# GIN edge sweep reworked: edge attributes pre-transposed on the host, four-deep gather buffers, shared scratch for the capped window table, and a semaphore clear after the constants stage

A Trainium2 kernel in raw Bass, reviewed for correctness before it was run.

## The reference

~~~python
import numpy as np
import jax
import jax.numpy as jnp
def _softmax(x, axis=-1):
    return jax.nn.softmax(x, axis=axis)
def _gelu(x):
    return jax.nn.gelu(x, approximate=True)
def _silu(x):
    return jax.nn.silu(x)
def _sigmoid(x):
    return jax.nn.sigmoid(x)
def _layernorm(x, axis=-1, eps=1e-05):
    m = jnp.mean(x, axis=axis, keepdims=True)
    v = jnp.var(x, axis=axis, keepdims=True)
    return (x - m) / jnp.sqrt(v + eps)
def _scatter_add(tgt, idx, src, axis=0):
    return tgt.at[idx].add(src)
def _segment_sum(src, seg, n):
    return jax.ops.segment_sum(src, seg, n)
kernel_name = 'mk_gnn_preln_d2_gnn_r8_34df1c'
def setup_inputs(seed: int=0):
    np.random.seed(seed)
    _w = jnp.asarray
    def _rec_inputs():
        import jax
        import jax.numpy as jnp
        _gk = jax.random.key(seed)
        x = -0.0003713 + 1 * jax.random.normal(jax.random.fold_in(_gk, 1), (12500, 128), jnp.float32)
        src = jax.random.randint(jax.random.fold_in(_gk, 2), (200000,), 0, 12500, jnp.int32)
        dst = jnp.minimum((12500 * jax.random.uniform(jax.random.fold_in(_gk, 3), (200000,)) ** 2.0).astype(jnp.int32), 99999)
        _o = jnp.argsort(dst, stable=True)
        src = src[_o]
        dst = dst[_o]
        edge_attr_128 = 0.00013283 + 1.0001 * jax.random.normal(jax.random.fold_in(_gk, 12), (200000, 128), jnp.float32)
        edge_weight1 = jax.random.uniform(jax.random.fold_in(_gk, 14), (200000, 1), jnp.float32, 0.0, 0.999998)
        return (x, src, dst, edge_attr_128, edge_weight1)
    x, src, dst, edge_attr_128, edge_weight1 = _rec_inputs()
    def _L0_gnn_setup():
        import jax, jax.numpy as jnp
        import numpy as np
        N_NODES = 12500
        N_EDGES = 200000
        D = 128
        key = jax.random.key(seed)
        ks = jax.random.split(key, 6)
        feat = jax.random.normal(ks[0], (N_NODES, D), dtype=jnp.float32)
        src = jax.random.randint(ks[1], (N_EDGES,), 0, N_NODES, dtype=jnp.int32)
        dst = jax.random.randint(ks[2], (N_EDGES,), 0, N_NODES, dtype=jnp.int32)
        eps = jnp.zeros((1,), dtype=jnp.float32)
        scale = 1.0 / np.sqrt(D)
        W1 = jax.random.normal(ks[3], (D, D), dtype=jnp.float32) * scale
        b1 = jnp.zeros((D,), dtype=jnp.float32)
        W2 = jax.random.normal(ks[4], (D, D), dtype=jnp.float32) * scale
        b2 = jnp.zeros((D,), dtype=jnp.float32)
        return {'feat': feat, 'src': src, 'dst': dst, 'eps': eps, 'W1': W1, 'b1': b1, 'W2': W2, 'b2': b2}
    _L0_gnn_all = _L0_gnn_setup()
    _L0_gnn_in = {k: v for k, v in _L0_gnn_all.items() if k in ('eps', 'W1', 'b1', 'W2', 'b2')}
    del _L0_gnn_all
    def _L1_gnn_setup():
        import jax, jax.numpy as jnp
        import numpy as np
        N_NODES = 12500
        N_EDGES = 75000
        D = 128
        DE = 128
        EPS_LN = 1e-05
        EPS_SM = 1e-16
        key = jax.random.key(seed)
        ks = jax.random.split(key, 12)
        x = jax.random.normal(ks[0], (N_NODES, D), jnp.float32)
        edge_index = jax.random.randint(ks[1], (2, N_EDGES), 0, N_NODES, dtype=jnp.int64)
        edge_type = jax.random.uniform(ks[2], (N_EDGES, 1), jnp.float32)
        edge_vector = jax.random.normal(ks[3], (N_EDGES, DE), jnp.float32)
        s_t = 1.0 / np.sqrt(D + DE)
        s = 1.0 / np.sqrt(D)
        Wt = jax.random.normal(ks[4], (D + DE, D), jnp.float32) * s_t
        bt = jnp.zeros((D,), jnp.float32)
        Wq = jax.random.normal(ks[5], (D, D), jnp.float32) * s
        bq = jnp.zeros((D,), jnp.float32)
        Wk = jax.random.normal(ks[6], (D, D), jnp.float32) * s
        bk = jnp.zeros((D,), jnp.float32)
        Wv = jax.random.normal(ks[7], (D, D), jnp.float32) * s
        bv = jnp.zeros((D,), jnp.float32)
        gamma = jnp.ones((D,), jnp.float32)
        beta = jnp.zeros((D,), jnp.float32)
        return {'x': x, 'edge_index': edge_index, 'edge_type': edge_type, 'edge_vector': edge_vector, 'gamma': gamma, 'beta': beta, 'Wt': Wt, 'bt': bt, 'Wq': Wq, 'bq': bq, 'Wk': Wk, 'bk': bk, 'Wv': Wv, 'bv': bv}
    _L1_gnn_all = _L1_gnn_setup()
    _L1_gnn_in = {k: v for k, v in _L1_gnn_all.items() if k in ('gamma', 'beta', 'Wt', 'bt', 'Wq', 'bq', 'Wk', 'bk', 'Wv', 'bv')}
    del _L1_gnn_all
    return {'x': x, 'src': src, 'dst': dst, 'edge_attr_128': edge_attr_128, 'edge_weight1': edge_weight1, 'L0_gnn_eps': _L0_gnn_in['eps'], 'L0_gnn_W1': _L0_gnn_in['W1'], 'L0_gnn_b1': _L0_gnn_in['b1'], 'L0_gnn_W2': _L0_gnn_in['W2'], 'L0_gnn_b2': _L0_gnn_in['b2'], 'L1_gnn_gamma': _L1_gnn_in['gamma'], 'L1_gnn_beta': _L1_gnn_in['beta'], 'L1_gnn_Wt': _L1_gnn_in['Wt'], 'L1_gnn_bt': _L1_gnn_in['bt'], 'L1_gnn_Wq': _L1_gnn_in['Wq'], 'L1_gnn_bq': _L1_gnn_in['bq'], 'L1_gnn_Wk': _L1_gnn_in['Wk'], 'L1_gnn_bk': _L1_gnn_in['bk'], 'L1_gnn_Wv': _L1_gnn_in['Wv'], 'L1_gnn_bv': _L1_gnn_in['bv']}
def reference(x, src, dst, edge_attr_128, edge_weight1, L0_gnn_eps, L0_gnn_W1, L0_gnn_b1, L0_gnn_W2, L0_gnn_b2, L1_gnn_gamma, L1_gnn_beta, L1_gnn_Wt, L1_gnn_bt, L1_gnn_Wq, L1_gnn_bq, L1_gnn_Wk, L1_gnn_bk, L1_gnn_Wv, L1_gnn_bv):
    import jax
    import jax.numpy as jnp
    def _L0_gnn_ref(feat, src, dst, eps, W1, b1, W2, b2):
        import jax, jax.numpy as jnp
        import numpy as np
        N_NODES = 12500
        N_EDGES = 200000
        D = 128
        msgs = feat[src]
        neigh = jax.ops.segment_sum(msgs, dst, num_segments=N_NODES)
        rst = (1.0 + eps[0]) * feat + neigh
        h = jax.nn.relu(rst @ W1 + b1)
        h = h @ W2 + b2
        return jax.nn.relu(h)
    def _L1_gnn_ref(x, edge_index, edge_type, edge_vector, gamma, beta, Wt, bt, Wq, bq, Wk, bk, Wv, bv):
        import jax, jax.numpy as jnp
        import numpy as np
        N_NODES = 12500
        N_EDGES = 75000
        D = 128
        DE = 128
        EPS_LN = 1e-05
        EPS_SM = 1e-16
        d_sqrt = jnp.sqrt(jnp.asarray(D, x.dtype))
        residual = x
        mu = jnp.mean(x, axis=-1, keepdims=True)
        var = jnp.var(x, axis=-1, keepdims=True)
        h = (x - mu) / jnp.sqrt(var + EPS_LN) * gamma + beta
        src, dst = (edge_index[0], edge_index[1])
        x_j = h[src]
        x_i = h[dst]
        t = jax.nn.gelu(jnp.concatenate([x_j, edge_vector], axis=1) @ Wt + bt, approximate=False)
        q = x_i @ Wq + bq
        k = t @ Wk + bk
        attn = jnp.sum(k * q, axis=-1, keepdims=True)
        attn = attn * edge_type / d_sqrt
        m = jax.ops.segment_max(attn, dst, num_segments=N_NODES)
        e = jnp.exp(attn - m[dst])
        s = jax.ops.segment_sum(e, dst, num_segments=N_NODES)
        a = e / (s[dst] + EPS_SM)
        msg = a * (t @ Wv + bv)
        aggr = jax.ops.segment_sum(msg, dst, num_segments=N_NODES)
        return residual + jax.nn.gelu(aggr, approximate=False)
    edge_index = jnp.stack([src, dst])
    h = jnp.maximum(_layernorm(x, axis=-1), 0.0)
    x = x + _L0_gnn_ref(h, src, dst, L0_gnn_eps, L0_gnn_W1, L0_gnn_b1, L0_gnn_W2, L0_gnn_b2)
    h = jnp.maximum(_layernorm(x, axis=-1), 0.0)
    x = x + _L1_gnn_ref(h, edge_index, edge_weight1, edge_attr_128, L1_gnn_gamma, L1_gnn_beta, L1_gnn_Wt, L1_gnn_bt, L1_gnn_Wq, L1_gnn_bq, L1_gnn_Wk, L1_gnn_bk, L1_gnn_Wv, L1_gnn_bv)
    return x
_drawn_inputs = setup_inputs
def setup_inputs(seed=0):
    import zlib
    import numpy as np
    out = dict(_drawn_inputs(seed))
    spreads = {'L0_gnn_b1': (0.0, 0.8),
     'L0_gnn_b2': (0.0, 0.609),
     'L1_gnn_gamma': (1.0, 0.6),
     'L1_gnn_beta': (0.0, 0.8),
     'L1_gnn_bt': (0.0, 0.8),
     'L1_gnn_bq': (0.0, 0.8),
     'L1_gnn_bk': (0.0, 2.0),
     'L1_gnn_bv': (0.0, 0.8)}
    factors = {'edge_attr_128': 4.338, 'edge_weight1': 8.0, 'L1_gnn_Wq': 8.0, 'L1_gnn_Wk': 8.0}
    for name, (base, spread) in spreads.items():
        noise = np.random.default_rng([zlib.crc32(name.encode()), seed]).standard_normal(out[name].shape)
        drawn = base * np.exp(spread * noise) if base else spread * noise
        out[name] = jnp.asarray(drawn.astype(out[name].dtype))
    for name, factor in factors.items():
        out[name] = (out[name] * factor).astype(out[name].dtype)
    return out
~~~

## The kernel before

This version passed the check below.

Parts that the change does not touch are left out, as marked.

~~~python
from contextlib import ExitStack
import numpy as np
import concourse.bass as bass
from concourse import mybir
from concourse.alu_op_type import AluOpType as ALU
F32 = mybir.dt.float32
I32 = mybir.dt.int32
BF16 = mybir.dt.bfloat16
ACT = mybir.ActivationFunctionType
AX = mybir.AxisListType
P = 128
D = 128
N = 12500
E = 200000
WIN = 40
SUB = 2
BLOCK = P * SUB
BPC = 8
CHUNK = BPC * BLOCK
COLS = BPC * SUB
NCH = -(-E // CHUNK)
NBLK = NCH * BPC
QUADS = COLS // 4
CW = BPC * WIN
SPAN = 264
BIG = 1e30
FAR = 1e38
TILES = -(-(N + WIN) // P)
NP = TILES * P
PARTS = 4
WIDE = 96
QSPAN = SPAN - WIN + WIDE
NW = -(-(N + QSPAN) // P) * P
GT = 7
GROUPS = TILES // GT
GN = GT * P
HALF = GN // 2
PB = 112
KB = NBLK // PB
LN_EPS = 1e-5
SM_EPS = 1e-16
PEEL = 4
TAIL = E - (NCH - 1) * CHUNK
TAIL_BLOCKS = TAIL // BLOCK
TAIL_PARTS = (TAIL - TAIL_BLOCKS * BLOCK) // SUB
assert TILES % (2 * GT) == 0 and NBLK % PB == 0 and NCH % 4 == 2 and TAIL % SUB == 0 and HALF <= 512
def wait(eng, sem, value):
    if isinstance(value, int) and value <= 0:
        return
    eng.wait_ge(sem, value)
class Chunk:
    def __init__(self, base, n):
        self.j, self.k = n % 2, n % 4
        self.c = n if base is None else 4 * base + n
# ... lines 55 to 68 left out
def over_stages(eng, step):
    def at(base, n):
        step(*(Chunk(base, n - k) if base is not None or 0 <= n - k < NCH else None for k in range(4)))
    for n in range(PEEL):
# ... lines 73 to 80 left out
def build_gnn(nc, a):
    with ExitStack() as ctx:
        def sb(name, shape, dt=F32):
            return ctx.enter_context(nc.sbuf_tensor(name, shape, dt))
        h0 = nc.dram_tensor("h0_rows", [NP, D], F32, kind="Internal").ap()
        res = nc.dram_tensor("residual_rows", [NP, D], F32, kind="Internal").ap()
        arow = nc.dram_tensor("source_rows", [NP, D], F32, kind="Internal").ap()
        qk = nc.dram_tensor("qk_cols", [D, NW], F32, kind="Internal").ap()
        ck = nc.dram_tensor("qk_bias_cols", [1, NW], F32, kind="Internal").ap()
        fades = nc.dram_tensor("fades", [2, SPAN], F32, kind="Internal").ap()
        ew = nc.dram_tensor("edge_products", [NCH, P, COLS * D], F32, kind="Internal").ap()
        first = nc.dram_tensor("first_starts", [1, NBLK + NCH], F32, kind="Internal").ap()
        g = {
            "acc": sb("acc", [P, NW]),
            "ident": sb("ident", [P, P]),
            "ones": sb("ones", [P, P]),
            "iota": sb("iota", [P, WIN]),
            "dst": sb("dst", [P, NBLK, SUB]),
            "rel": sb("rel", [P, NBLK, SUB]),
            "start": sb("start", [1, NBLK + NCH]),
            "capped": sb("capped", [1, NBLK + NCH]),
            "base": sb("base", [1, NBLK + NCH], I32),
            "offset": sb("offset", [1, NBLK], I32),
            "span": sb("span", [1, 1], I32),
            "eps1": sb("eps1", [P, 1]),
            "spare": sb("spare", [1, 1]),
        }
# ... lines 108 to 113 left out
        with nc.sbuf_tensor("rows", [33, NW], F32) as rows:
# ... lines 115 to 117 left out
class Stage:
    def __init__(self, nc, ctx, name):
        self.nc, self.ctx, self.name, self.sems = nc, ctx, name, []
    def sb(self, name, shape, dt=F32):
        return self.ctx.enter_context(self.nc.sbuf_tensor(f"{self.name}_{name}", shape, dt))
    def two(self, name, shape, dt=F32):
        return [self.sb(f"{name}{j}", shape, dt) for j in range(2)]
    def ps(self, name, shape=(P, 512)):
        return self.ctx.enter_context(self.nc.psum_tensor(f"{self.name}_{name}", list(shape), F32))
    def sem(self, name):
        s = self.ctx.enter_context(self.nc.semaphore(f"{self.name}_{name}"))
        self.sems.append(s)
        return s
    def sem2(self, name):
        return [self.sem(f"{name}_{j}") for j in range(2)]
    def clear(self, gathers=False):
        self.nc.all_engine_barrier()
        if gathers:
# ... lines 136 to 140 left out
def constants(nc, a, g):
    with ExitStack() as ctx:
        st = Stage(nc, ctx, "constants")
        iota_i = st.sb("iota_i", [P, WIN], I32)
        zeroed, identity_ready, iota_ready = st.sem("zeroed"), st.sem("identity_ready"), st.sem("iota_ready")
        eps_in, ones_ready, float_ready = st.sem("eps_in"), st.sem("ones_ready"), st.sem("float_ready")
        block = ctx.enter_context(nc.Block())
        @block.sync
        def _(sp):
            sp.dma_start(g["eps1"][:, :], a["eps"].to_broadcast([P, 1])).then_inc(eps_in, 16)
        @block.gpsimd
        def _(gp):
            gp.memset(g["ident"][:, :], 0.0).then_inc(zeroed, 1)
            gp.iota(iota_i[:, :], pattern=[[1, WIN]], base=0, channel_multiplier=0).then_inc(iota_ready, 1)
            gp.wait_ge(zeroed, 1)
            gp.affine_select(out=g["ident"][:, :], in_=g["ident"][:, :], compare_op=ALU.not_equal, fill=1.0,
                             base=0, pattern=[[-1, P]], channel_multiplier=1).then_inc(identity_ready, 1)
            gp.wait_ge(identity_ready, 1)
        @block.vector
        def _(v):
            v.memset(g["ones"][:, :], 1.0).then_inc(ones_ready, 1)
            v.wait_ge(iota_ready, 1)
            v.tensor_copy(g["iota"][:, :], iota_i[:, :]).then_inc(float_ready, 1)
            v.wait_ge(eps_in, 16)
            v.tensor_scalar(g["eps1"][:, :], g["eps1"][:, :], 1.0, None, ALU.add).then_inc(float_ready, 1)
            v.wait_ge(float_ready, 2)
            v.wait_ge(ones_ready, 1)
NORM_STEPS = ("stats", "held", "means", "var", "std", "rstd", "shift")
def norm_steps(st, name):
    return {**{k: st.sem(f"{name}_{k}") for k in NORM_STEPS}, "spare": st.sb(name + "_spare", [1, 1])}
def norm_moments(v, x, m, s, G):
    for t in range(GT):
        v.bn_stats(m["stats"][:, t, :], x[:, t, :]).then_inc(s["stats"], 1)
    wait(v, s["stats"], (G + 1) * GT)
    wait(v, s["held"], G)
    v.tensor_tensor(s["spare"][:, :], m["eps"][0:1, 0:1], m["eps"][0:1, 0:1], ALU.mult).then_inc(s["held"], 1)
    for t in range(GT):
        v.bn_aggr(m["mv"][:, t, :], m["stats"][:, t, :]).then_inc(s["means"], 1)
    wait(v, s["means"], (G + 1) * GT)
    v.tensor_scalar(m["var"][:, :], m["mv"][:, :, 1], LN_EPS, None, ALU.add).then_inc(s["var"], 1)
def norm_root(act, m, s, G):
    wait(act, s["var"], G + 1)
# ... lines 183 to 190 left out
def norm_buffers(st, g):
    return [{"stats": st.sb(f"stats{u}", [P, GT, 6]), "mv": st.sb(f"mv{u}", [P, GT, 2]), "eps": g["eps1"],
             **{k: st.sb(f"{k}{u}", [P, GT]) for k in ("var", "std", "rstd", "shift")}} for u in range(2)]
def node_norm(nc, a, g, h0):
    with ExitStack() as ctx:
        st = Stage(nc, ctx, "node_norm")
# ... lines 197 to 234 left out
        def _(act):
# ... lines 236 to 244 left out
            def keep(G, i, u):
# ... lines 246 to 248 left out
                act.activation(g["acc"][:, bass.ds(G * GN, GN)], hT[u][:, 0:GN], ACT.Copy,
                               scale=g["eps1"][:, 0:1]).then_inc(acc_ready, 1)
            def both(i, first):
                for f in (root, scale, keep):
# ... lines 253 to 261 left out
        def _(pe):
            def step(G, i, u):
                wait(pe, h_ready, (G + 1) * GT)
                wait(pe, acc_ready, G - 1)
                for t in range(GT):
                    mm = pe.transpose(hT[u][:, t * P:(t + 1) * P], h[u][:, t, :], g["ident"][:, :])
                mm.then_inc(hT_ready, 1)
            pairs(pe, step)
def edge_tables(nc, a, g, first):
    with ExitStack() as ctx:
# ... lines 272 to 288 left out
        def _(sp):
            sp.dma_start(by_block[:, :, :], a["dst_blocks"].rearrange("(k p) e -> p k e", p=PB)).then_inc(blocks_in, 16)
            sp.dma_start(by_edge[:, :, :], a["dst_cols"].rearrange("p (b s) -> p b s", s=SUB)).then_inc(dst_in, 16)
            sp.wait_ge(start_ready, 2)
# ... lines 293 to 295 left out
        def _(v):
            v.wait_ge(blocks_in, 16)
            v.tensor_reduce(low[:, :], by_block[:, :, :], AX.X, ALU.min).then_inc(low_ready, 1)
            v.tensor_reduce(high[:, :], by_block[:, :, :], AX.X, ALU.max).then_inc(high_ready, 1)
            v.wait_ge(dst_in, 16)
# ... lines 301 to 303 left out
            for half in range(2):
                at, n = 4 * PB * half, min(KB - 4 * half, 4) * PB
                v.tensor_copy(low_row[0:1, at:at + n], low_ps[0:1, 512 * half:512 * half + n]).then_inc(copied, 1)
                v.tensor_copy(high_row[0:1, at:at + n], high_ps[0:1, 512 * half:512 * half + n]).then_inc(copied, 1)
            v.wait_ge(copied, 4)
            v.tensor_reduce(chunk_low[:, :], by_chunk(low_row[:, :]), AX.X, ALU.min).then_inc(chunks_ready, 1)
            v.wait_ge(chunks_ready, 1)
            v.tensor_scalar(latest[:, :], chunk_low[:, :], float(SPAN - WIN), None, ALU.add).then_inc(latest_ready, 1)
            v.tensor_copy(start[0:1, NBLK:NBLK + NCH], chunk_low[:, :]).then_inc(start_ready, 1)
            v.wait_ge(latest_ready, 1)
            v.tensor_tensor(by_chunk(start[0:1, 0:NBLK]), by_chunk(low_row[:, :]),
                            latest[:, :].unsqueeze(2).to_broadcast([1, NCH, BPC]), ALU.min).then_inc(start_ready, 1)
            v.wait_ge(start_ready, 2)
            v.tensor_tensor(wide[:, :], high_row[:, :], start[0:1, 0:NBLK], ALU.subtract).then_inc(tables_ready, 1)
            v.wait_ge(tables_ready, 2)
            v.tensor_reduce(g["span"][0:1, 0:1], wide[:, :], AX.X, ALU.max).then_inc(tables_ready, 1)
            v.wait_ge(tables_ready, 3)
        @block.tensor
        def _(pe):
            def turn(column, out, ready, turned):
                pe.wait_ge(ready, 1)
                for k in range(KB):
                    at = 512 * (k // 4) + PB * (k % 4)
                    mm = pe.matmul(out[0:1, at:at + PB], column[:, k:k + 1], g["ident"][0:PB, 0:PB], start=True, stop=True)
                mm.then_inc(turned, 1)
            turn(low, low_ps, low_ready, low_turned)
            turn(high, high_ps, high_ready, high_turned)
def next_windows(nc, g, st, s):
    bank = s["bank"]
    half = NBLK // 2
    with nc.Block() as block:
        @block.vector
        def _(v):
            v.tensor_scalar(g["capped"][:, :], g["start"][:, :], float(N), None, ALU.min).then_inc(s["capped"], 1)
            v.wait_ge(s["capped"], 1)
            v.tensor_copy(g["base"][:, :], g["capped"][:, :]).then_inc(s["tables"], 1)
            v.tensor_tensor(g["offset"][:, :].rearrange("p (c b) -> p c b", b=BPC),
                            g["capped"][0:1, 0:NBLK].rearrange("p (c b) -> p c b", b=BPC),
                            g["capped"][0:1, NBLK:NBLK + NCH].unsqueeze(2).to_broadcast([1, NCH, BPC]),
                            ALU.subtract).then_inc(s["tables"], 1)
            v.tensor_scalar(g["start"][:, :], g["start"][:, :], float(WIN), None, ALU.add).then_inc(s["tables"], 1)
            v.wait_ge(s["spread"], 2)
            for k in range(2):
                v.tensor_tensor(g["rel"][:, k * half:(k + 1) * half, :], g["dst"][:, k * half:(k + 1) * half, :],
                                bank[k][:, 0:half].unsqueeze(2).to_broadcast([P, half, SUB]),
                                ALU.subtract).then_inc(s["tables"], 1)
            v.wait_ge(s["tables"], 5)
        @block.tensor
        def _(pe):
            pe.wait_ge(s["capped"], 1)
            for k in range(2):
                pe.matmul(bank[k][:, 0:half], g["ones"][0:1, :], g["capped"][0:1, k * half:(k + 1) * half],
                          start=True, stop=True).then_inc(s["spread"], 1)
def onehot_op(v, g, out, c, op=ALU.is_equal):
    rel = g["rel"][:, bass.ds(c * BPC, BPC), :].rearrange("p b s -> p (b s)")
    return v.tensor_tensor(out[:, :, :], g["iota"][:, :].unsqueeze(1).to_broadcast([P, COLS, WIN]),
                           rel.unsqueeze(2).to_broadcast([P, COLS, WIN]), op)
def load_bases(eng, regs, g, c):
# ... lines 362 to 368 left out
def inside(eng, reg):
    return eng.snap(reg, min_val=0, max_val=SPAN - WIN)
def hold(gp, g, held, c):
    wait(gp, held, c)
    gp.tensor_tensor(g["spare"][0:1, 0:1], g["ones"][0:1, 0:1], g["ones"][0:1, 0:1], ALU.mult).then_inc(held, 1)
def gather_chunk(gp, idx, rows, out, done, op=ALU.bypass, cols=range(COLS)):
    for k in cols:
        gp.indirect_dma_start(out=out[:, k, :], out_offset=None, in_=rows[:, :], compute_op=op,
                              in_offset=bass.IndirectOffsetOnAxis(ap=idx[:, k:k + 1], axis=0)).then_inc(done, 16)
def gin_sweeps(nc, a, g, h0, ew, first, span):
    with ExitStack() as ctx:
        st = Stage(nc, ctx, "gin")
        wt = st.sb("wt_edge", [P, D])
        idx = st.two("idx", [P, COLS], I32)
        hs = st.two("hs", [P, COLS, D])
        hot = st.two("hot", [P, COLS, WIN])
        ev, ews = st.two("ev", [P, COLS, D]), st.two("ews", [P, COLS, D])
        evT = st.two("evT", [P, 512])
        sums = [st.ps(f"sums{j}") for j in range(2)]
        evT_ps = [st.ps(f"evT_ps{j}") for j in range(2)]
        ew_ps = [st.ps(f"ew_ps{j}") for j in range(2)]
        bank = [st.ps(f"wbank{j}") for j in range(2)]
        w = {"bank": bank, "capped": st.sem("w_capped"), "tables": st.sem("w_tables"), "spread": st.sem("w_spread")}
        setup, held = st.sem("setup"), st.sem("held")
        idx_in, gathered, ev_in, ew_out = st.sem2("idx_in"), st.sem2("gathered"), st.sem2("ev_in"), st.sem2("ew_out")
        hot_ready, sums_ready, added = st.sem("hot_ready"), st.sem("sums_ready"), st.sem("added")
        turned, evT_sb, product, ew_sb = st.sem("turned"), st.sem("evT_sb"), st.sem("product"), st.sem("ew_sb")
        src = a["src_chunks"]
        dve_regs = [nc.vector.alloc_register(f"gin_win{b}") for b in range(BPC)]
        with nc.Block() as block:
            @block.sync
            def _(sp):
                sp.dma_start(wt[:, :], a["Wt"][D:2 * D, :]).then_inc(setup, 16)
                sp.dma_start(g["start"][:, :], first).then_inc(setup, 16)
                sp.wait_ge(setup, 32)
        with nc.Fori(0, span + 1, WIN):
            st.clear(gathers=True)
            next_windows(nc, g, st, w)
            with nc.Block() as block:
                @block.sync
                def _(sp):
                    def step(f, bk):
                        if not f:
                            return
                        c, h, j = f.c, f.h, f.j
                        wait(sp, gathered[j], 16 * COLS * h)
                        sp.dma_start(idx[j][:, :], src[bass.ds(c, 1)].rearrange("a p k -> p (a k)")).then_inc(idx_in[j], 16)
                        wait(sp, turned, QUADS * (c - 1))
                        if not f.last:
                            sp.dma_start(ev[j][:, :, :].rearrange("p (b s) d -> p b s d", s=SUB),
                                         a["edge_attr"][bass.ds(c * CHUNK, CHUNK), :].rearrange(
                                             "(b p s) d -> p b s d", p=P, s=SUB)).then_inc(ev_in[j], 16)
                            return
                        full = a["edge_attr"][c * CHUNK:c * CHUNK + TAIL_BLOCKS * BLOCK, :]
                        sp.dma_start(ev[j][:, 0:TAIL_BLOCKS * SUB, :].rearrange("p (b s) d -> p b s d", s=SUB),
                                     full.rearrange("(b p s) d -> p b s d", p=P, s=SUB)).then_inc(ev_in[j], 16)
                        part = a["edge_attr"][c * CHUNK + TAIL_BLOCKS * BLOCK:E, :]
                        sp.dma_start(ev[j][0:TAIL_PARTS, TAIL_BLOCKS * SUB:(TAIL_BLOCKS + 1) * SUB, :],
                                     part.rearrange("(p s) d -> p s d", s=SUB)).then_inc(ev_in[j], 16)
                    over_chunks(sp, step)
                @block.gpsimd
                def _(gp):
                    def step(f, bk):
                        if f:
                            wait(gp, idx_in[f.j], 16 * (f.h + 1))
                            wait(gp, sums_ready, f.c - 1)
                            hold(gp, g, held, f.c)
                            gather_chunk(gp, idx[f.j], h0, hs[f.j], gathered[f.j])
                    over_chunks(gp, step)
                @block.tensor
                def _(pe):
                    def turn_edges(f, q):
                        if q == 0:
                            wait(pe, ev_in[f.j], 16 * (f.h + 1) + (16 if f.last else 0))
                        wait(pe, evT_sb, QUADS * f.c + q - 1)
                        for k in range(4):
                            mm = pe.transpose(evT_ps[q % 2][:, k * P:(k + 1) * P], ev[f.j][:, 4 * q + k, :], g["ident"][:, :])
                        mm.then_inc(turned, 1)
                    def edge_product(f, q):
                        wait(pe, evT_sb, QUADS * f.c + q + 1)
                        wait(pe, ew_sb, QUADS * f.c + q - 1)
                        for k in range(4):
                            mm = pe.matmul(ew_ps[q % 2][:, k * P:(k + 1) * P], evT[q % 2][:, k * P:(k + 1) * P],
                                           wt[:, :], start=True, stop=True)
                        mm.then_inc(product, 1)
                    def add_rows(bk):
                        c, h, j = bk.c, bk.h, bk.j
                        wait(pe, gathered[j], 16 * COLS * (h + 1))
                        wait(pe, hot_ready, c + 1)
                        wait(pe, added, (c - 1) * BPC)
                        for b in range(BPC):
                            for k in range(b * SUB, (b + 1) * SUB):
                                mm = pe.matmul(sums[j][:, b * WIN:(b + 1) * WIN], hs[j][:, k, :], hot[j][:, k, :],
                                               start=(k % SUB == 0), stop=(k % SUB == SUB - 1))
                        mm.then_inc(sums_ready, 1)
                    def step(f, bk):
                        if f:
                            turn_edges(f, 0)
                            for q in range(1, QUADS):
                                turn_edges(f, q)
                                edge_product(f, q - 1)
                            edge_product(f, QUADS - 1)
                        if bk:
                            add_rows(bk)
                    over_chunks(pe, step)
                @block.scalar
                def _(act):
                    def step(f, bk):
                        def copy_product(q):
                            wait(act, product, QUADS * f.c + q + 1)
                            if q == 0:
                                wait(act, ew_out[f.j], 16 * f.h)
                            act.activation(ews[f.j][:, 4 * q:4 * q + 4, :].rearrange("p k d -> p (k d)"),
                                           ew_ps[q % 2][:, :], ACT.Copy).then_inc(ew_sb, 1)
                        if not f:
                            return
                        for q in range(QUADS):
                            wait(act, turned, QUADS * f.c + q + 1)
                            wait(act, product, QUADS * f.c + q - 1)
                            act.activation(evT[q % 2][:, :], evT_ps[q % 2][:, :], ACT.Copy).then_inc(evT_sb, 1)
                            if q:
                                copy_product(q - 1)
                        copy_product(QUADS - 1)
                        wait(act, ew_sb, QUADS * (f.c + 1))
                        act.dma_start(ew[bass.ds(f.c, 1)].rearrange("a p n -> p (a n)"),
                                      ews[f.j][:, :, :].rearrange("p k d -> p (k d)")).then_inc(ew_out[f.j], 16)
                    over_chunks(act, step)
                    for j in range(2):
                        act.wait_ge(ew_out[j], 16 * (NCH // 2))
                @block.vector
                def _(v):
                    def step(f, bk):
                        if f:
                            wait(v, sums_ready, f.c - 1)
                            onehot_op(v, g, hot[f.j], f.c).then_inc(hot_ready, 1)
                        if bk:
                            load_bases(v, dve_regs, g, bk.c)
                            for b in range(BPC):
                                at = window(v, dve_regs[b])
                                if b == 0:
                                    wait(v, sums_ready, bk.c + 1)
                                wait(v, added, bk.c * BPC + b)
                                v.tensor_tensor(g["acc"][:, bass.ds(at, WIN)], g["acc"][:, bass.ds(at, WIN)],
                                                sums[bk.j][:, b * WIN:(b + 1) * WIN], ALU.add).then_inc(added, 1)
                    over_chunks(v, step)
                    v.wait_ge(added, NCH * BPC)
def node_mid(nc, a, g, res, arow, qk, ck):
    with ExitStack() as ctx:
        st = Stage(nc, ctx, "node_mid")
        W = {k: st.sb("w_" + k, [P, D]) for k in ("W1", "W2", "Wt", "Wq", "WkT", "b2", "bt")}
# ... lines 519 to 558 left out
        def _(sp):
# ... lines 560 to 562 left out
            for k in ("b2", "bt"):
                sp.dma_start(W[k][:, :], a[k].rearrange("(a d) -> a d", a=1).to_broadcast([P, D])).then_inc(weights_in, 16)
            for k in ("b1", "bq", "bk", "gamma", "beta"):
                sp.dma_start(col[k][:, :], a[k].rearrange("(d a) -> d a", a=1)).then_inc(weights_in, 16)
# ... lines 567 to 666 left out
        def _(v):
# ... lines 668 to 683 left out
            def renorm(G, i, u):
# ... lines 685 to 687 left out
                v.tensor_tensor(tiles["r"][u][:, :, :], tiles["x1"][u][:, :, :], tiles["h2"][u][:, :, :],
                                ALU.add).then_inc(s["r"], 1)
            def sources(G, i, u):
                wait(v, a_out[u], 16 * i)
                wait(v, s["a_ps"], G + 1)
                v.tensor_tensor(tiles["A"][u][:, :, :], pb[u][:, 0:GN].rearrange("p (t d) -> p t d", t=GT),
                                W["bt"][:, :].unsqueeze(1).to_broadcast([P, GT, D]), ALU.add).then_inc(s["a_sb"], 1)
            pairs(v, [residual, scales1, sources, renorm, scales2], [sources])
def attention_sweeps(nc, a, g, arow, ew, qk, ck, fades, first, span):
    with ExitStack() as ctx:
# ... lines 698 to 734 left out
        with nc.Block() as block:
# ... lines 736 to 749 left out
            @block.gpsimd
            def _(gp):
                gp.memset(rows[32:33, :], 0.0).then_inc(s["sadded"], 1)
                for j in range(2):
                    gp.wait_ge(s["sadded"], j + 1)
                    gp.memset(e_hot[j][:, :, :], 0.0).then_inc(s["sadded"], 1)
                gp.wait_ge(s["sadded"], 3)
                gp.memset(rows[0:1, NW // 2:NW], -BIG).then_inc(s["sadded"], 1)
                gp.wait_ge(s["sadded"], 4)
        with nc.Fori(0, span + 1, WIN):
            st.clear(gathers=True)
            next_windows(nc, g, st, w)
            with nc.Block() as block:
                @block.sync
                def _(sp):
                    def loads(f):
                        c, h, j = f.c, f.h, f.j
                        load_span(sp, sp_reg, g, c)
                        k, uses = f.two_before
                        wait(sp, gathered[k], 16 * COLS * uses)
                        sp.dma_start(idx[j][:, :], src[bass.ds(c, 1)].rearrange("a p k -> p (a k)")).then_inc(idx_in[j], 16)
                        for r in range(PARTS):
                            wait(sp, s["t_used"], PARTS * (c - 4) + r + 1)
                            sp.dma_start(t[f.k][:, r * pc:(r + 1) * pc, :].rearrange("p k d -> p (k d)"),
                                         ew[bass.ds(c, 1), :, r * pc * D:(r + 1) * pc * D].rearrange(
                                             "a p n -> p (a n)")).then_inc(ew_in[f.k][r], 16)
                        wait(sp, s["sc_q"], QUADS * (c - 1))
                        at = window(sp, sp_reg)
                        sp.dma_start(qw[j][:, :], qk[:, bass.ds(at, QSPAN)]).then_inc(qw_in[j], 16)
                        wait(sp, s["biased"], BPC * (c - 1))
                        at = window(sp, sp_reg)
                        sp.dma_start(cw[j][:, :], ck[:, bass.ds(at, SPAN)].to_broadcast([P, SPAN])).then_inc(qw_in[j], 16)
                    def spread_fade(bk):
                        c, h, j = bk.c, bk.h, bk.j
                        wait(sp, fade_out[j], 16 * (h + 1))
                        sp.dma_start(fade[j][:, :], fades[j:j + 1, :].to_broadcast([P, SPAN])).then_inc(fade_in[j], 16)
                    def step(f, mid, late, last):
                        if f:
                            loads(f)
# ... lines 789 to 791 left out
                @block.gpsimd
                def _(gp):
                    def step(f, bk):
                        if f:
                            wait(gp, idx_in[f.j], 16 * (f.h + 1))
                            for r in range(PARTS):
                                wait(gp, ew_in[f.k][r], 16 * (f.g + 1))
                                hold(gp, g, held, PARTS * f.c + r)
                                gather_chunk(gp, idx[f.j], arow, t[f.k], gathered[f.k], ALU.add,
# ... lines 801 to 803 left out
                def _(pe):
                    def turn_gelu(f, q):
                        c, h, j = f.c, f.h, f.j
                        wait(pe, s["t_sb"], QUADS * c + q + 1)
                        wait(pe, s["tT_sb"], QUADS * c + q - 1)
                        for k in range(4):
                            mm = pe.transpose(tT_ps[q % 2][:, k * P:(k + 1) * P], t[f.k][:, 4 * q + k, :], g["ident"][:, :])
                        mm.then_inc(s["tT_ps"], 1)
                    def scores(f, q):
                        c, h, j = f.c, f.h, f.j
                        if q == 0:
                            wait(pe, qw_in[j], 32 * (h + 1))
                            wait(pe, s["biased"], BPC * c)
                        wait(pe, s["tT_sb"], QUADS * c + q + 1)
                        for n in range(4 * q, 4 * q + 4):
                            if n % SUB == 0:
                                off = inside(pe, pe_regs[f.k][n // SUB])
                            o = 512 * (n // half) + (n % half) * WIN
                            mm = pe.matmul(sc_ps[:, o:o + WIDE], tT[q % 2][:, (n % 4) * P:(n % 4 + 1) * P],
                                           qw[j][:, bass.ds(off, WIDE)], start=True, stop=True)
                        mm.then_inc(s["sc_q"], 1)
                    def turn_scores(bk):
                        c = bk.c
                        wait(pe, s["xm"], c + 1)
                        wait(pe, s["bm"], c)
                        for k in range(BPC // 2):
                            mm = pe.transpose(xm_bank[0:2 * WIN, k * P:(k + 1) * P], xm[:, k * 2 * WIN:(k + 1) * 2 * WIN],
                                              g["ident"][:, :])
                        mm.then_inc(s["xm_ps"], 1)
                    def spread_maxima(bk):
                        c = bk.c
                        wait(pe, s["bm"], c + 1)
                        wait(pe, s["below"], BPC * c)
                        for k in range(BPC // 2):
                            mm = pe.matmul(row_bank[0:1, k * 2 * WIN:(k + 1) * 2 * WIN], bm[:, k:k + 1],
                                           g["ident"][0:2 * WIN, 0:2 * WIN], start=True, stop=True)
                        mm.then_inc(s["bm_ps"], 1)
                    def spread_running(bk):
                        wait(pe, s["raised"], BPC * (bk.c + 1))
                        pe.matmul(row_bank[:, 0:SPAN], g["ones"][0:1, :], mnew[:, :], start=True, stop=True).then_inc(s["mnew_ps"], 1)
                    def sums(bk):
                        c, h, j = bk.c, bk.h, bk.j
# ... lines 846 to 1027 left out
def node_end(nc, a, g, res):
    with ExitStack() as ctx:
# ... lines 1030 to 1054 left out
        def _(sp):
            sp.dma_start(wv[:, :], a["Wv"]).then_inc(weights_in, 16)
            sp.dma_start(bv[:, :], a["bv"].rearrange("(a d) -> a d", a=1).to_broadcast([P, D])).then_inc(weights_in, 16)
            def load(G, i, u):
                wait(sp, s["oo"], G - 1)
# ... lines 1060 to 1067 left out
        def _(act):
            def take(G, i, u):
                wait(act, s["pv"], G - 1)
                act.activation(tc[u][:, :, :].rearrange("p t d -> p (t d)"), g["acc"][:, bass.ds(G * GN, GN)],
                               ACT.Copy).then_inc(s["tc"], 1)
                act.activation(sr[u][0:1, :], g["rows"][32:33, bass.ds(G * GN, GN)], ACT.Copy).then_inc(s["sr"], 1)
            def gelu(G, i, u):
                wait(act, s["num"], (G + 1) * GT)
# ... lines 1076 to 1082 left out
        def _(pe):
            pe.wait_ge(weights_in, 32)
            def products(G, i, u):
# ... lines 1086 to 1091 left out
                for t in range(GT):
                    mm = pe.matmul(pd[u][:, t:t + 1], sr[u][0:1, t * P:(t + 1) * P], g["ones"][0:1, 0:1],
                                   start=True, stop=True)
                mm.then_inc(s["pv"], 1)
            pairs(pe, [products])
        @block.vector
        def _(v):
            def inverse(G, i, u):
# ... lines 1100 to 1103 left out
                wait(v, s["total"], G + 1)
                v.tensor_scalar(den[u][:, :], total[u][:, :], SM_EPS, None, ALU.add).then_inc(s["den"], 1)
                wait(v, s["den"], G + 1)
                v.reciprocal(rden[u][:, :], den[u][:, :]).then_inc(s["rden"], 1)
            def bias(G, i, u):
                for t in range(GT):
                    v.scalar_tensor_tensor(num[u][:, t, :], bv[:, :], total[u][:, t:t + 1], pv[u][:, t * P:(t + 1) * P],
                                           ALU.mult, ALU.add).then_inc(s["num"], 1)
            def finish(G, i, u):
                wait(v, s["gl"], (G + 1) * GT)
                wait(v, r_in[u], 16 * (i + 1))
                wait(v, o_out[u], 16 * i)
                v.tensor_tensor(oo[u][:, :, :], gl[u][:, :, :], rr[u][:, :, :], ALU.add).then_inc(s["oo"], 1)
            v.wait_ge(weights_in, 32)
            pairs(v, [inverse, bias, finish])
def kernel(x, src, dst, edge_attr_128, edge_weight1, L0_gnn_eps, L0_gnn_W1, L0_gnn_b1, L0_gnn_W2, L0_gnn_b2,
# ... lines 1120 to 1123 left out
    pad = NCH * CHUNK - E
    def chunked(v, fill):
        v = np.concatenate([np.asarray(v).reshape(-1), np.full(pad, fill, np.asarray(v).dtype)])
        return v.reshape(NCH, BPC, P, SUB).transpose(0, 2, 1, 3)
    dst_pad = np.concatenate([np.asarray(dst), np.full(pad, N, np.asarray(dst).dtype)])
    cols = lambda v: np.ascontiguousarray(v.transpose(1, 0, 2, 3).reshape(P, NBLK * SUB))
    arrays = {
        "x": np.pad(np.asarray(x), ((0, NP - N), (0, 0))),
        "src_chunks": np.ascontiguousarray(chunked(src, 0).reshape(NCH, P, COLS)),
        "dst_cols": cols(chunked(dst, N)),
        "dst_blocks": dst_pad.reshape(NBLK, BLOCK),
        "wgt_cols": cols(chunked(edge_weight1, 0)),
        "edge_attr": np.asarray(edge_attr_128),
        "eps": np.asarray(L0_gnn_eps).reshape(1, 1),
        "W1": L0_gnn_W1, "b1": L0_gnn_b1, "W2": L0_gnn_W2, "b2": L0_gnn_b2,
        "gamma": L1_gnn_gamma, "beta": L1_gnn_beta, "Wt": L1_gnn_Wt, "bt": L1_gnn_bt,
        "Wq": L1_gnn_Wq, "bq": L1_gnn_bq, "WkT": np.ascontiguousarray(np.asarray(L1_gnn_Wk).T), "bk": L1_gnn_bk,
        "Wv": L1_gnn_Wv, "bv": L1_gnn_bv,
    }
    arrays = {k: np.ascontiguousarray(v) for k, v in arrays.items()}
    nc = bacc.Bacc("TRN2", target_bir_lowering=False, num_devices=1)
    a = {k: nc.dram_tensor("in_" + k, list(v.shape), mybir.dt.from_np(v.dtype), kind="ExternalInput").ap()
         for k, v in arrays.items()}
    a["out"] = nc.dram_tensor("out_rows", [NP, D], F32, kind="ExternalOutput").ap()
# ... lines 1148 to 1151 left out
~~~

## The change

The sweep drops the on-chip transposes of the edge attributes. The host lays them out as `edge_attr_cols` [NCH, D, CHUNK], zero-padded, so each chunk loads straight into `evT` as the stationary operand. `idx` and `hs` go four deep, so gathers can run further ahead of the scatter matmuls. The capped window table moves from its own SBUF tensor into a chunk buffer that is idle at the start of a sweep, and the constants stage now clears its semaphores.

~~~diff
--- before.py
+++ after.py
@@ -39,12 +39,9 @@
 KB = NBLK // PB
 LN_EPS = 1e-5
 SM_EPS = 1e-16
 PEEL = 4
-TAIL = E - (NCH - 1) * CHUNK
-TAIL_BLOCKS = TAIL // BLOCK
-TAIL_PARTS = (TAIL - TAIL_BLOCKS * BLOCK) // SUB
-assert TILES % (2 * GT) == 0 and NBLK % PB == 0 and NCH % 4 == 2 and TAIL % SUB == 0 and HALF <= 512
+assert TILES % (2 * GT) == 0 and NBLK % PB == 0 and NCH % 4 == 2 and HALF <= 512
 def wait(eng, sem, value):
     if isinstance(value, int) and value <= 0:
         return
     eng.wait_ge(sem, value)
@@ -97,9 +94,8 @@
             "iota": sb("iota", [P, WIN]),
             "dst": sb("dst", [P, NBLK, SUB]),
             "rel": sb("rel", [P, NBLK, SUB]),
             "start": sb("start", [1, NBLK + NCH]),
-            "capped": sb("capped", [1, NBLK + NCH]),
             "base": sb("base", [1, NBLK + NCH], I32),
             "offset": sb("offset", [1, NBLK], I32),
             "span": sb("span", [1, 1], I32),
             "eps1": sb("eps1", [P, 1]),
@@ -143,29 +139,30 @@
         st = Stage(nc, ctx, "constants")
         iota_i = st.sb("iota_i", [P, WIN], I32)
         zeroed, identity_ready, iota_ready = st.sem("zeroed"), st.sem("identity_ready"), st.sem("iota_ready")
         eps_in, ones_ready, float_ready = st.sem("eps_in"), st.sem("ones_ready"), st.sem("float_ready")
-        block = ctx.enter_context(nc.Block())
-        @block.sync
-        def _(sp):
-            sp.dma_start(g["eps1"][:, :], a["eps"].to_broadcast([P, 1])).then_inc(eps_in, 16)
-        @block.gpsimd
-        def _(gp):
-            gp.memset(g["ident"][:, :], 0.0).then_inc(zeroed, 1)
-            gp.iota(iota_i[:, :], pattern=[[1, WIN]], base=0, channel_multiplier=0).then_inc(iota_ready, 1)
-            gp.wait_ge(zeroed, 1)
-            gp.affine_select(out=g["ident"][:, :], in_=g["ident"][:, :], compare_op=ALU.not_equal, fill=1.0,
-                             base=0, pattern=[[-1, P]], channel_multiplier=1).then_inc(identity_ready, 1)
-            gp.wait_ge(identity_ready, 1)
-        @block.vector
-        def _(v):
-            v.memset(g["ones"][:, :], 1.0).then_inc(ones_ready, 1)
-            v.wait_ge(iota_ready, 1)
-            v.tensor_copy(g["iota"][:, :], iota_i[:, :]).then_inc(float_ready, 1)
-            v.wait_ge(eps_in, 16)
-            v.tensor_scalar(g["eps1"][:, :], g["eps1"][:, :], 1.0, None, ALU.add).then_inc(float_ready, 1)
-            v.wait_ge(float_ready, 2)
-            v.wait_ge(ones_ready, 1)
+        with nc.Block() as block:
+            @block.sync
+            def _(sp):
+                sp.dma_start(g["eps1"][:, :], a["eps"].to_broadcast([P, 1])).then_inc(eps_in, 16)
+            @block.gpsimd
+            def _(gp):
+                gp.memset(g["ident"][:, :], 0.0).then_inc(zeroed, 1)
+                gp.iota(iota_i[:, :], pattern=[[1, WIN]], base=0, channel_multiplier=0).then_inc(iota_ready, 1)
+                gp.wait_ge(zeroed, 1)
+                gp.affine_select(out=g["ident"][:, :], in_=g["ident"][:, :], compare_op=ALU.not_equal, fill=1.0,
+                                 base=0, pattern=[[-1, P]], channel_multiplier=1).then_inc(identity_ready, 1)
+                gp.wait_ge(identity_ready, 1)
+            @block.vector
+            def _(v):
+                v.memset(g["ones"][:, :], 1.0).then_inc(ones_ready, 1)
+                v.wait_ge(iota_ready, 1)
+                v.tensor_copy(g["iota"][:, :], iota_i[:, :]).then_inc(float_ready, 1)
+                v.wait_ge(eps_in, 16)
+                v.tensor_scalar(g["eps1"][:, :], g["eps1"][:, :], 1.0, None, ALU.add).then_inc(float_ready, 1)
+                v.wait_ge(float_ready, 2)
+                v.wait_ge(ones_ready, 1)
+        st.clear()
 NORM_STEPS = ("stats", "held", "means", "var", "std", "rstd", "shift")
 def norm_steps(st, name):
     return {**{k: st.sem(f"{name}_{k}") for k in NORM_STEPS}, "spare": st.sb(name + "_spare", [1, 1])}
 def norm_moments(v, x, m, s, G):
@@ -327,20 +324,21 @@
                     mm = pe.matmul(out[0:1, at:at + PB], column[:, k:k + 1], g["ident"][0:PB, 0:PB], start=True, stop=True)
                 mm.then_inc(turned, 1)
             turn(low, low_ps, low_ready, low_turned)
             turn(high, high_ps, high_ready, high_turned)
-def next_windows(nc, g, st, s):
+def next_windows(nc, g, st, s, scratch):
     bank = s["bank"]
     half = NBLK // 2
+    capped = scratch[0:1, 0:NBLK + NCH]
     with nc.Block() as block:
         @block.vector
         def _(v):
-            v.tensor_scalar(g["capped"][:, :], g["start"][:, :], float(N), None, ALU.min).then_inc(s["capped"], 1)
+            v.tensor_scalar(capped, g["start"][:, :], float(N), None, ALU.min).then_inc(s["capped"], 1)
             v.wait_ge(s["capped"], 1)
-            v.tensor_copy(g["base"][:, :], g["capped"][:, :]).then_inc(s["tables"], 1)
+            v.tensor_copy(g["base"][:, :], capped).then_inc(s["tables"], 1)
             v.tensor_tensor(g["offset"][:, :].rearrange("p (c b) -> p c b", b=BPC),
-                            g["capped"][0:1, 0:NBLK].rearrange("p (c b) -> p c b", b=BPC),
-                            g["capped"][0:1, NBLK:NBLK + NCH].unsqueeze(2).to_broadcast([1, NCH, BPC]),
+                            capped[:, 0:NBLK].rearrange("p (c b) -> p c b", b=BPC),
+                            capped[:, NBLK:NBLK + NCH].unsqueeze(2).to_broadcast([1, NCH, BPC]),
                             ALU.subtract).then_inc(s["tables"], 1)
             v.tensor_scalar(g["start"][:, :], g["start"][:, :], float(WIN), None, ALU.add).then_inc(s["tables"], 1)
             v.wait_ge(s["spread"], 2)
             for k in range(2):
@@ -351,9 +349,9 @@
         @block.tensor
         def _(pe):
             pe.wait_ge(s["capped"], 1)
             for k in range(2):
-                pe.matmul(bank[k][:, 0:half], g["ones"][0:1, :], g["capped"][0:1, k * half:(k + 1) * half],
+                pe.matmul(bank[k][:, 0:half], g["ones"][0:1, :], capped[:, k * half:(k + 1) * half],
                           start=True, stop=True).then_inc(s["spread"], 1)
 def onehot_op(v, g, out, c, op=ALU.is_equal):
     rel = g["rel"][:, bass.ds(c * BPC, BPC), :].rearrange("p b s -> p (b s)")
     return v.tensor_tensor(out[:, :, :], g["iota"][:, :].unsqueeze(1).to_broadcast([P, COLS, WIN]),
@@ -378,22 +376,21 @@
 def gin_sweeps(nc, a, g, h0, ew, first, span):
     with ExitStack() as ctx:
         st = Stage(nc, ctx, "gin")
         wt = st.sb("wt_edge", [P, D])
-        idx = st.two("idx", [P, COLS], I32)
-        hs = st.two("hs", [P, COLS, D])
+        idx = [st.sb(f"idx{k}", [P, COLS], I32) for k in range(4)]
+        hs = [st.sb(f"hs{k}", [P, COLS, D]) for k in range(4)]
         hot = st.two("hot", [P, COLS, WIN])
-        ev, ews = st.two("ev", [P, COLS, D]), st.two("ews", [P, COLS, D])
-        evT = st.two("evT", [P, 512])
+        evT, ews = st.two("evT", [P, COLS * P]), st.two("ews", [P, COLS, D])
         sums = [st.ps(f"sums{j}") for j in range(2)]
-        evT_ps = [st.ps(f"evT_ps{j}") for j in range(2)]
         ew_ps = [st.ps(f"ew_ps{j}") for j in range(2)]
         bank = [st.ps(f"wbank{j}") for j in range(2)]
         w = {"bank": bank, "capped": st.sem("w_capped"), "tables": st.sem("w_tables"), "spread": st.sem("w_spread")}
         setup, held = st.sem("setup"), st.sem("held")
-        idx_in, gathered, ev_in, ew_out = st.sem2("idx_in"), st.sem2("gathered"), st.sem2("ev_in"), st.sem2("ew_out")
+        idx_in, gathered = ([st.sem(f"{x}_{k}") for k in range(4)] for x in ("idx_in", "gathered"))
+        ev_in, ew_out = st.sem2("ev_in"), st.sem2("ew_out")
         hot_ready, sums_ready, added = st.sem("hot_ready"), st.sem("sums_ready"), st.sem("added")
-        turned, evT_sb, product, ew_sb = st.sem("turned"), st.sem("evT_sb"), st.sem("product"), st.sem("ew_sb")
+        product, ew_sb = st.sem("product"), st.sem("ew_sb")
         src = a["src_chunks"]
         dve_regs = [nc.vector.alloc_register(f"gin_win{b}") for b in range(BPC)]
         with nc.Block() as block:
             @block.sync
@@ -402,73 +399,56 @@
                 sp.dma_start(g["start"][:, :], first).then_inc(setup, 16)
                 sp.wait_ge(setup, 32)
         with nc.Fori(0, span + 1, WIN):
             st.clear(gathers=True)
-            next_windows(nc, g, st, w)
+            next_windows(nc, g, st, w, hs[0][:, :, :].rearrange("p k d -> p (k d)"))
             with nc.Block() as block:
                 @block.sync
                 def _(sp):
                     def step(f, bk):
                         if not f:
                             return
-                        c, h, j = f.c, f.h, f.j
-                        wait(sp, gathered[j], 16 * COLS * h)
-                        sp.dma_start(idx[j][:, :], src[bass.ds(c, 1)].rearrange("a p k -> p (a k)")).then_inc(idx_in[j], 16)
-                        wait(sp, turned, QUADS * (c - 1))
-                        if not f.last:
-                            sp.dma_start(ev[j][:, :, :].rearrange("p (b s) d -> p b s d", s=SUB),
-                                         a["edge_attr"][bass.ds(c * CHUNK, CHUNK), :].rearrange(
-                                             "(b p s) d -> p b s d", p=P, s=SUB)).then_inc(ev_in[j], 16)
-                            return
-                        full = a["edge_attr"][c * CHUNK:c * CHUNK + TAIL_BLOCKS * BLOCK, :]
-                        sp.dma_start(ev[j][:, 0:TAIL_BLOCKS * SUB, :].rearrange("p (b s) d -> p b s d", s=SUB),
-                                     full.rearrange("(b p s) d -> p b s d", p=P, s=SUB)).then_inc(ev_in[j], 16)
-                        part = a["edge_attr"][c * CHUNK + TAIL_BLOCKS * BLOCK:E, :]
-                        sp.dma_start(ev[j][0:TAIL_PARTS, TAIL_BLOCKS * SUB:(TAIL_BLOCKS + 1) * SUB, :],
-                                     part.rearrange("(p s) d -> p s d", s=SUB)).then_inc(ev_in[j], 16)
+                        c, j, k = f.c, f.j, f.k
+                        wait(sp, gathered[k], 16 * COLS * f.g)
+                        sp.dma_start(idx[k][:, :], src[bass.ds(c, 1)].rearrange("a p k -> p (a k)")).then_inc(idx_in[k], 16)
+                        wait(sp, product, QUADS * (c - 1))
+                        sp.dma_start(evT[j][:, :], a["edge_attr_cols"][bass.ds(c, 1)].rearrange(
+                            "a d e -> d (a e)")).then_inc(ev_in[j], 16)
                     over_chunks(sp, step)
                 @block.gpsimd
                 def _(gp):
                     def step(f, bk):
                         if f:
-                            wait(gp, idx_in[f.j], 16 * (f.h + 1))
-                            wait(gp, sums_ready, f.c - 1)
+                            wait(gp, idx_in[f.k], 16 * (f.g + 1))
+                            wait(gp, sums_ready, f.c - 3)
                             hold(gp, g, held, f.c)
-                            gather_chunk(gp, idx[f.j], h0, hs[f.j], gathered[f.j])
+                            gather_chunk(gp, idx[f.k], h0, hs[f.k], gathered[f.k])
                     over_chunks(gp, step)
                 @block.tensor
                 def _(pe):
-                    def turn_edges(f, q):
+                    def edge_product(f, q):
                         if q == 0:
-                            wait(pe, ev_in[f.j], 16 * (f.h + 1) + (16 if f.last else 0))
-                        wait(pe, evT_sb, QUADS * f.c + q - 1)
-                        for k in range(4):
-                            mm = pe.transpose(evT_ps[q % 2][:, k * P:(k + 1) * P], ev[f.j][:, 4 * q + k, :], g["ident"][:, :])
-                        mm.then_inc(turned, 1)
-                    def edge_product(f, q):
-                        wait(pe, evT_sb, QUADS * f.c + q + 1)
+                            wait(pe, ev_in[f.j], 16 * (f.h + 1))
                         wait(pe, ew_sb, QUADS * f.c + q - 1)
                         for k in range(4):
-                            mm = pe.matmul(ew_ps[q % 2][:, k * P:(k + 1) * P], evT[q % 2][:, k * P:(k + 1) * P],
+                            at = (4 * q + k) * P
+                            mm = pe.matmul(ew_ps[q % 2][:, k * P:(k + 1) * P], evT[f.j][:, at:at + P],
                                            wt[:, :], start=True, stop=True)
                         mm.then_inc(product, 1)
                     def add_rows(bk):
-                        c, h, j = bk.c, bk.h, bk.j
-                        wait(pe, gathered[j], 16 * COLS * (h + 1))
+                        c, j = bk.c, bk.j
+                        wait(pe, gathered[bk.k], 16 * COLS * (bk.g + 1))
                         wait(pe, hot_ready, c + 1)
                         wait(pe, added, (c - 1) * BPC)
                         for b in range(BPC):
                             for k in range(b * SUB, (b + 1) * SUB):
-                                mm = pe.matmul(sums[j][:, b * WIN:(b + 1) * WIN], hs[j][:, k, :], hot[j][:, k, :],
+                                mm = pe.matmul(sums[j][:, b * WIN:(b + 1) * WIN], hs[bk.k][:, k, :], hot[j][:, k, :],
                                                start=(k % SUB == 0), stop=(k % SUB == SUB - 1))
                         mm.then_inc(sums_ready, 1)
                     def step(f, bk):
                         if f:
-                            turn_edges(f, 0)
-                            for q in range(1, QUADS):
-                                turn_edges(f, q)
-                                edge_product(f, q - 1)
-                            edge_product(f, QUADS - 1)
+                            for q in range(QUADS):
+                                edge_product(f, q)
                         if bk:
                             add_rows(bk)
                     over_chunks(pe, step)
                 @block.scalar
@@ -482,14 +462,9 @@
                                            ew_ps[q % 2][:, :], ACT.Copy).then_inc(ew_sb, 1)
                         if not f:
                             return
                         for q in range(QUADS):
-                            wait(act, turned, QUADS * f.c + q + 1)
-                            wait(act, product, QUADS * f.c + q - 1)
-                            act.activation(evT[q % 2][:, :], evT_ps[q % 2][:, :], ACT.Copy).then_inc(evT_sb, 1)
-                            if q:
-                                copy_product(q - 1)
-                        copy_product(QUADS - 1)
+                            copy_product(q)
                         wait(act, ew_sb, QUADS * (f.c + 1))
                         act.dma_start(ew[bass.ds(f.c, 1)].rearrange("a p n -> p (a n)"),
                                       ews[f.j][:, :, :].rearrange("p k d -> p (k d)")).then_inc(ew_out[f.j], 16)
                     over_chunks(act, step)
@@ -757,9 +732,9 @@
                 gp.memset(rows[0:1, NW // 2:NW], -BIG).then_inc(s["sadded"], 1)
                 gp.wait_ge(s["sadded"], 4)
         with nc.Fori(0, span + 1, WIN):
             st.clear(gathers=True)
-            next_windows(nc, g, st, w)
+            next_windows(nc, g, st, w, t[0][:, :, :].rearrange("p k d -> p (k d)"))
             with nc.Block() as block:
                 @block.sync
                 def _(sp):
                     def loads(f):
@@ -1126,15 +1101,16 @@
         v = np.concatenate([np.asarray(v).reshape(-1), np.full(pad, fill, np.asarray(v).dtype)])
         return v.reshape(NCH, BPC, P, SUB).transpose(0, 2, 1, 3)
     dst_pad = np.concatenate([np.asarray(dst), np.full(pad, N, np.asarray(dst).dtype)])
     cols = lambda v: np.ascontiguousarray(v.transpose(1, 0, 2, 3).reshape(P, NBLK * SUB))
+    edges = np.pad(np.asarray(edge_attr_128), ((0, pad), (0, 0))).reshape(NCH, BPC, P, SUB, D)
     arrays = {
         "x": np.pad(np.asarray(x), ((0, NP - N), (0, 0))),
         "src_chunks": np.ascontiguousarray(chunked(src, 0).reshape(NCH, P, COLS)),
         "dst_cols": cols(chunked(dst, N)),
         "dst_blocks": dst_pad.reshape(NBLK, BLOCK),
         "wgt_cols": cols(chunked(edge_weight1, 0)),
-        "edge_attr": np.asarray(edge_attr_128),
+        "edge_attr_cols": edges.transpose(0, 4, 1, 3, 2).reshape(NCH, D, CHUNK),
         "eps": np.asarray(L0_gnn_eps).reshape(1, 1),
         "W1": L0_gnn_W1, "b1": L0_gnn_b1, "W2": L0_gnn_W2, "b2": L0_gnn_b2,
         "gamma": L1_gnn_gamma, "beta": L1_gnn_beta, "Wt": L1_gnn_Wt, "bt": L1_gnn_bt,
         "Wq": L1_gnn_Wq, "bq": L1_gnn_bq, "WkT": np.ascontiguousarray(np.asarray(L1_gnn_Wk).T), "bk": L1_gnn_bk,
~~~

## The check

The check is the build for the chip, then a run in the instruction-level simulator with its race detector on. The run must end, and the outputs must be finite and agree with the reference within bounds. The ways it can end:

A. it passes
B. a data race: two accesses to the same memory (SBUF, PSUM or DRAM) that nothing orders, a PSUM bank conflict among them
C. a semaphore race: a wait that different increments can meet, or an increment or clear that is not ordered with a wait and can change what the wait sees
D. deadlock or hang: instructions wait on each other for ever, whether the build finds the cycle, the simulator stops, or the run times out
E. NaN or inf turns up in an output or on the way
F. wrong values: finite, but they differ from the reference by more than the check allows
G. a read of memory that was never written or still holds another tile's data, or an access out of bounds
H. the build refuses the kernel: no space, an operand or instruction that the hardware rules do not allow, or a check of the builder such as low-precision accumulation
I. the chip stops the program with an error

## The review, before the run

Real sizes: NCH = 98, NBLK = 784, COLS = 16, QUADS = 4, CHUNK = 2048, pad = 704.

**Scratch in `hs[0]` / `t[0]`.** This is the riskiest reuse.
- `capped` takes 882 of 2048 floats on partition 0. DVE writes it; DVE and PE read it; the chunk 0 gather (gin) or the `ew` load (attention) then overwrites it.
- Inside the block, PE waits on `s["capped"]`. DVE waits `s["spread"]` at 2 and `s["tables"]` at 5 (base, offset, start, two rel), so every reader has finished before DVE leaves.
- The handover to gpsimd rests on the barrier at the end of `nc.Block()`. The old code already needs that barrier: sync loads `g["base"]` in the next block with no semaphore.
- The previous trip's last user is chunk 96 (96 % 4 = 0). PE waits for its gather, DVE waits `added` at 784, and `st.clear` opens with a barrier.

**`hs` and `idx`, four deep.**
- Chunk c overwrites `hs[k]`, last read by chunk c-4. `wait(gp, sums_ready, f.c - 3)` is exactly c-4 finished.
- `idx[k]` is reloaded after `gathered[k]` reaches 256·g, which means all sixteen gathers of chunk c-4.
- PE waits 256·(g+1). Chunk c+4 cannot gather into `hs[k]` before `sums_ready` is c+1, so no other increment can meet that wait.
- `idx_in[k]` has one load in flight at a time.

**Seam of the unrolled loop.** `bk` at n = 3 needs k = 3 and g = base. The definition of `g` is not shown. `f.g` is already used by the attention gathers, and `h` must floor the same way for `bk`. This place deserves the least trust.

**`evT`.** Sync writes it after `product` ≥ 4(c-1), the end of chunk c-2, which used the same buffer. PE waits `ev_in[j]` at 16(h+1). The last chunk is now one full DMA, so dropping the extra 16 is right.

**`ew_ps` and `ews`.** Quad 4c+q reuses the bank of the quad two earlier, and `ew_sb` ≥ 4c+q-1 says that quad was copied. ACT waits `product` ≥ 4c+q+1, and `ew_out[j]` ≥ 16h before refilling `ews[j]`. The final `ew_out` waits are 16·49 for each j, which matches 98 chunks.

**Deadlock.** At chunk c sync needs the gather of c-4 and the product of c-2. Both need only loads already issued. At step n PE needs `hot_ready` = n, and DVE produces it before it waits for `sums_ready` = n. No cycle found.

**Layout.** The host transpose (0, 4, 1, 3, 2) gives column (b·SUB+s)·128+p. The matmul slice at (4q+k)·128 is therefore column 4q+k of the old `ev`, with p as output partition. The view `"a d e -> d (a e)"` has a = 1, like the existing `ew` and `src` views. Padded edges are zero, their weight is zero and their dst is N, so they stay out of the kept rows.

**Constants.** Each of the six semaphores is waited on by its consumer before the block ends, and `clear` then starts with a barrier. Clearing to zero can only help later stages.

**Space.** gin takes about 71 KB per partition beside about 76 KB of globals, within the roughly 208 KiB usable that the Trainium skill's "SBUF — State Buffer" page gives. PSUM goes from eight banks to six. Semaphores go from 20 to 22.

**Gather depth.** At most 64 gathers of 128 rows can be outstanding, about nine descriptors per engine each, or 576. That is more than before but modest.

**Leftover names.** The shown code no longer reads `g["capped"]`, `a["edge_attr"]` or `TAIL`. A hidden use would stop the build.

**Numerics.** These are the same fp32 products, minus transposes that only moved data.

Chances: A 86%, B 4%, C 3%, D 3%, E 0.5%, F 1%, G 0.5%, H 1.5%, I 0.5%.

Forecast: A.

## The result

The version passed the check. It also gave the right result on a Trainium2 chip.

## Which parts matter

Each of these was run through the same check:

- the change without its part at lines 43 to 167 (from `TAIL = E - (NCH - 1) * CHUNK`) of the kernel before: passed the check

## Why

The version passed the check, and it gave the right result on a Trainium2 chip. The orderings below come from the printed code. The slips named are reasoned and were not run.

**Capped table in a chunk buffer.** `capped` is 784 + 98 = 882 floats on partition 0 of `hs[0]` or `t[0]`. The first writer of the next block gets no help from its own counter: `wait(gp, sums_ready, f.c - 3)` at chunk 0 is not positive, so `wait` returns at once. The `t_used` wait in the attention sweep behaves the same way there.

Order therefore comes from inside `next_windows`. `v.wait_ge(s["spread"], 2)` covers both matmuls that read the table, and `v.wait_ge(s["tables"], 5)` covers the DVE readers. The end of the block then holds back the other engines. The old code appears to rely on that end of block too: in the attention sweep `load_span(sp, sp_reg, g, c)` follows it on the sync engine with no semaphore wait printed before it, though the body of `load_span` is left out. Without that end of block, a gather or load could land on a table still being read.

**Four `hs` and `idx` buffers.** Chunk c refills the buffer of chunk c-4. `sums_ready` at c-3 means chunks 0 to c-4 are summed. A bound of c-4 would leave the last reader of that buffer unordered with the new gather.

On the reading side the count is `16 * COLS * (bk.g + 1)`, which is 256 per use of a buffer. Keeping the old `h` there would break chunk 2. The chunk 6 gather on gpsimd waits for `sums_ready` at 3. PE's `add_rows` for chunk 2 would ask for 512 on `gathered[2]`, a count that the chunk 6 gather has to complete. PE would wait for that gather, and the gather would wait for PE's own sum.

**`evT`.** `wait(sp, product, QUADS * (c - 1))` means every product up to chunk c-2, the last user of the same buffer, has finished. The last chunk now arrives in one DMA, so `16 * (f.h + 1)` without the old extra 16 is the right count. Keeping the extra 16 would leave PE waiting for an increment that never comes.

**Host layout.** `edges.transpose(0, 4, 1, 3, 2)` puts an edge at column (b·2+s)·128+p. The slice at `(4 * q + k) * P` is therefore the old column 4q+k with p as the output partition. Swapping the last two axes would keep the total size, and so the final reshape, and pair edges with the wrong rows: finite wrong values.

**Product banks.** Quad 4c+q waits for `ew_sb` at 4c+q-1, which says that the quad two earlier in the same bank has been copied out.

**Constants, globals and assertion.** The run with lines 43 to 167 left as before also passed. The new `st.clear()` after the constants, the removal of the old `capped` tensor and the removal of the `TAIL` names are therefore not needed for the pass.

The evidence does not settle whether that clear protects any later stage. It gives no separate result for the scratch reuse, the deeper buffers or the host layout, since no run left one of those out. The definition of the chunk's `g`, and all of `clear` after its opening barrier and the `if gathers:` line, are not printed.

## On a chip

A right result was obtained on a Trainium2 chip, so the pass carried over for that run. The change raises the number of Pool-queue gathers that may be outstanding from two chunks to four, and the Trainium skill's "Debugging Trainium Hangs" page lists too many descriptors for the SBUF carveout on that queue as a cause of hangs. Nothing shown measures how much room is left under that limit.

## The review in hindsight

The forecast was right. The deciding step was to take each reused buffer and turn its wait into a chunk number: "`wait(gp, sums_ready, f.c - 3)` is exactly c-4 finished", `product` at 4(c-1) as the end of chunk c-2, and the scratch table's readers closed by `spread` at 2 and `tables` at 5.

The review put its least trust in `bk.g` at the seam of the unrolled loop. The definition lies in lines left out, so naming it as open was fair. The run ended, so a hang there did not occur.

"Clearing to zero can only help later stages" was stated with little support, since most of the body of `clear` is also left out. The run with that region left as before shows only that the pass does not depend on it.

## What to carry to other kernels

When a buffer ring grows from two to four, recompute every wait on it: the reader's per-buffer count and the index that selects the semaphore must change together, and the writer's bound must change too if the writer is to run further ahead. When a scratch table moves into a buffer that a later block fills, check that every reader is waited for or drained before that later block starts, because the filler's own wait is often skipped on its first use. When a transpose moves to the host, write out the flat column formula and compare it with the slice that the matmul takes.
